# A change to a kernel

A Trainium2 kernel in raw Bass. Each change is traced through the code before it is run; then its result is given, and at the end why.

## The inputs

The reference program's inputs, by name, type and shape:

~~~text
x: float32 [8, 64, 256]
ctx_1024: float32 [8, 1024, 256]
mask_BxSxS2_ik1: int32 [8, 64, 1024]
L0_xattn_w_q: float32 [256, 256]
L0_xattn_w_k: float32 [256, 256]
L0_xattn_w_v: float32 [256, 256]
L0_xattn_w_o: float32 [256, 256]
L0_xattn_b_q: float32 [256]
L0_xattn_b_k: float32 [256]
L0_xattn_b_v: float32 [256]
L0_xattn_b_o: float32 [256]
L0_attn_log_dt: float32 [256, 1]
L0_attn_inv_w_real: float32 [256, 16]
L0_attn_w_imaginary: float32 [256, 16]
L0_attn_B: float32 [256, 16, 2]
L0_attn_P: float32 [1, 256, 16, 2]
L0_attn_C: float32 [256, 16, 2]
L0_attn_D: float32 [256]
L0_ffn_keys: float32 [16, 256]
L0_ffn_w1: float32 [16, 1024, 256]
L0_ffn_b1: float32 [16, 1024]
L0_ffn_w2: float32 [16, 256, 1024]
L0_ffn_b2: float32 [16, 256]
L0_ffn_rw: float32 [16, 256]
L0_ffn_rb: float32 [16]
L1_xattn_gamma: float32 [256]
L1_xattn_beta: float32 [256]
L1_attn_W_in: float32 [1024, 256]
L1_attn_W_out: float32 [256, 512]
L1_attn_W_sB: float32 [16, 512]
L1_attn_W_sC: float32 [16, 512]
L1_attn_W_sD1: float32 [128, 512]
L1_attn_W_sD2: float32 [512, 128]
L1_attn_conv_w: float32 [512, 1, 4]
L1_attn_conv_b: float32 [512]
L1_attn_A_param: float32 [512, 16]
L1_attn_D_param: float32 [512]
L1_ffn_gate_w: float32 [8, 256]
L1_ffn_wg: float32 [8, 128, 256]
L1_ffn_wu: float32 [8, 128, 256]
L1_ffn_wd: float32 [8, 256, 128]
L1_ffn_sg: float32 [128, 256]
L1_ffn_su: float32 [128, 256]
L1_ffn_sd: float32 [256, 128]
~~~

## The kernel

This version passes the check below. Parts that the changes do not touch are left out, as marked.

~~~python
from contextlib import ExitStack
import concourse.bass as bass
import numpy as np
from concourse import mybir
F32 = mybir.dt.float32
F32R = mybir.dt.float32r
I32 = mybir.dt.int32
ACT = mybir.ActivationFunctionType
ALU = mybir.AluOpType
AX = mybir.AxisListType
P = 128
B, S, D = 8, 64, 256
KEYS = 1024
TOK = B * S
TC = TOK // P
# ... lines 16 to 19 left out
PAIRS, PAIR_W = HPC // 2, 2 * DH
EPS = 1e-5
NSTATE, MODES = 16, 5
# ... lines 23 to 26 left out
DI, DISCR, KER = 512, 128, 4
CC = DI // P
# ... lines 29 to 32 left out
GS = 2
GROUPS = NSTATE // GS
FB = 3
# ... lines 36 to 42 stand in the diff
STAGE_AT, PHASE_AT, PLAN_END = 51 * 1024, 83 * 1024, 207 * 1024
def columns(widths):
    at, out = 0, {}
    for name, width in widths:
        out[name] = (at, at + width)
        at += width
    return out, at
FIRST, FIRST_W = columns([("wq", DC * 2 * D), ("bq", STACKS), ("wk", DC * D), ("bk", DC), ("wv", DC * D)])
TABLE, TABLE_W = columns([
    ("ident", P), ("quad", 4), ("pick", PAIR_W), ("before0", E0 * E0),
    ("before1", ROUTED1 * ROUTED1), ("ar", MODES), ("ai", MODES), ("cr", MODES), ("ci", MODES),
    ("alpha", B * MODES), ("beta", B * MODES), ("ones", P), ("minus_half", TC), ("minus_one", DC * MODES)])
LATER, LATER_W = columns([
# ... lines 56 to 61 left out
def part(tile, layout, name):
    a, b = layout[name]
    return tile[:, a:b]
class Order:
    def __init__(self, eng, sem):
        self.eng, self.sem, self.count = eng, sem, 0
    def mark(self, ins):
        self.count += 1
        ins.then_inc(self.sem, 1)
    def settle(self):
        self.eng.wait_ge(self.sem, self.count)
# ... lines 73 to 78 stand in the diff
    shape[axis] = n
    return ap.broadcast_to(shape)
def build(nc, d, out):
    ctx = ExitStack()
    with ctx:
        names = set()
        def sem(name):
            assert name not in names
            names.add(name)
            return ctx.enter_context(nc.semaphore(name))
        base = -(-nc.sbuf_base // 64) * 64
        place = {"common": base, "stage": base + STAGE_AT, "phase": base + PHASE_AT}
        ends = {"common": place["stage"], "stage": place["phase"], "phase": base + PLAN_END}
        def sb(region, name, shape, dt=F32):
            width = int(np.prod(shape[1:])) * 4
            at = place[region]
            place[region] = at + -(-width // 64) * 64
            assert place[region] <= ends[region], (name, region, place[region] - ends[region])
            return nc.alloc_sbuf_tensor_at(name, shape, dt, offset=at)
        first = sb("common", "first", [P, FIRST_W])
        table = sb("common", "table", [P, TABLE_W])
        later = sb("common", "later", [P, LATER_W])
        rows = sb("common", "rows", [P, ROWS_W])
        b2 = sb("common", "b2", [E0, D])
        X = sb("common", "X", [P, TC, D])
        xn = sb("common", "xn", [P, TC, D])
        xnT = sb("common", "xnT", [P, DC, TOK])
        stats = sb("common", "stats", [P, TC, 6])
        moments = sb("common", "moments", [P, TC, 2])
        vareps = sb("common", "vareps", [P, TC])
        rstd = sb("common", "rstd", [P, TC])
        taps = sb("common", "taps", [P, B, DC])
        key_sum = sb("common", "key_sum", [P, DC, E0])
# ... lines 112 to 117 stand in the diff
        place["stage"] = base + STAGE_AT
        ctx_hi, ctx_lo = [], []
        for k in range(2):
            ctx_hi.append(sb("stage", f"ctx_hi{k}", [P, DC, KEYS], F32R))
            ctx_lo.append(sb("stage", f"ctx_lo{k}", [P, DC, KEYS], F32R))
        top = place["phase"]
        ctx_raw = sb("phase", "ctx_raw", [P, DC, KEYS])
        w_kv = [[sb("phase", f"w_{n}_{part_of}", [P, DC, D], F32R) for part_of in ("hi", "lo")] for n in "kv"]
        k_stack = sb("phase", "k_stack", [P, STACKS, KEYS], F32R)
        V = sb("phase", "V", [P, KC, D])
        probs = [sb("phase", f"probs{k}", [P, KEYS]) for k in range(2)]
        probsT = [sb("phase", f"probsT{k}", [P, KC, PAIRS, P]) for k in range(DC)]
        q_part = [sb("phase", f"q_{n}", [P, STACKS, TOK], F32R) for n in ("hi", "lo")]
        q_stack = [sb("phase", f"q_stack_{n}", [P, STACKS, 4, S], F32R) for n in ("hi", "lo")]
        negmax_raw = [sb("phase", f"negmax_raw{k}", [P, 1]) for k in range(2)]
        negmax = [sb("phase", f"negmax{k}", [P, 1]) for k in range(2)]
        sums = [sb("phase", f"sums{k}", [P, PAIRS]) for k in range(DC)]
        inv_sums = [sb("phase", f"inv_sums{k}", [P, PAIRS]) for k in range(DC)]
        inv_diag = sb("phase", "inv_diag", [P, PAIRS, P])
        own = sb("phase", "own", [P, 2, S])
        attn = sb("phase", "attn", [P, DC, P])
        s4 = {n: sb("phase", "s4_" + n, [P, DC * NSTATE]) for n in ("wr", "wi", "ew")}
        s4v = sb("phase", "s4_v", [P, 7, DC * NSTATE])
        s4t = sb("phase", "s4_t", [P, DC * NSTATE])
        s4g = [sb("phase", f"s4_g{k}", [P, MODES, DC * NSTATE]) for k in range(6)]
        s4p = sb("phase", "s4_p", [P, 8, MODES * DC, NSTATE])
        s4s = sb("phase", "s4_s", [P, 14, MODES, DC])
        s4dt = sb("phase", "s4_dt", [P, DC])
        s4l = [sb("phase", f"s4_l{k}", [P, B, DC, MODES]) for k in range(2)]
        place["phase"] = top
        conv = [sb("phase", f"conv{k}", [P, DC, TOK]) for k in range(2)]
        w_hi, w_lo = [], []
        for k in range(2):
            w_hi.append(sb("phase", f"w_hi{k}", [P, EW], F32R))
            w_lo.append(sb("phase", f"w_lo{k}", [P, EW], F32R))
        x_hi = sb("phase", "x_hi", [P, DC, TOK], F32R)
        x_lo = sb("phase", "x_lo", [P, DC, TOK], F32R)
        h_full = [sb("phase", f"h_full{k}", [P, TOK]) for k in range(2)]
        h_hi = [sb("phase", f"h_hi{k}", [P, TOK], F32R) for k in range(4)]
        h_lo = [sb("phase", f"h_lo{k}", [P, TOK], F32R) for k in range(4)]
        logits = sb("phase", "logits", [P, TC, E0])
        squares = sb("phase", "squares", [P, D])
        sumsq = sb("phase", "sumsq", [P, TC])
        above = sb("phase", "above", [P, TC, E0, E0])
        tied = sb("phase", "tied", [P, TC, E0, E0])
        rank = sb("phase", "rank", [P, TC, E0])
        best = sb("phase", "best", [P, TC])
        gate = sb("phase", "gate", [P, TC, E0])
        gateT = sb("phase", "gateT", [E0, TC, P])
        place["phase"] = top
        place["stage"] = base + STAGE_AT
        mask = [sb("phase", f"mask{k}", [P, KEYS], I32) for k in range(2)]
        ctxT2, ctxN2 = [], []
        for p in range(TC):
            ctxT2.append(sb("phase" if p else "stage", f"ctxT2{p}", [P, 2, DC, KEYS]))
            ctxN2.append(sb("phase" if p else "stage", f"ctxN2{p}", [P, 2, KC, D]))
        probs2 = [sb("phase", f"probs2{k}", [P, KEYS]) for k in range(2)]
        probsT2 = sb("phase", "probsT2", [P, KC, P])
# ... lines 176 to 197 stand in the diff
        f_lo = [sb("phase", f"f_lo{k}", [P, 3 * D], F32R) for k in range(FB)]
        x1_hi = sb("phase", "x1_hi", [P, DC, TOK], F32R)
        x1_lo = sb("phase", "x1_lo", [P, DC, TOK], F32R)
        act_f = [sb("phase", f"act_f{k}", [P, TOK]) for k in range(FB)]
        hid_f = [sb("phase", f"hid_f{k}", [P, TOK]) for k in range(FB)]
        hid_hi = [sb("phase", f"hid_hi{k}", [P, TOK], F32R) for k in range(FB)]
        hid_lo = [sb("phase", f"hid_lo{k}", [P, TOK], F32R) for k in range(FB)]
        logits1 = sb("phase", "logits1", [P, TC, ROUTED1])
        above1 = sb("phase", "above1", [P, TC, ROUTED1, ROUTED1])
        tied1 = sb("phase", "tied1", [P, TC, ROUTED1, ROUTED1])
        rank1 = sb("phase", "rank1", [P, TC, ROUTED1])
        best1 = sb("phase", "best1", [P, TC])
        gate1 = sb("phase", "gate1", [P, TC, E1])
        banks = ctx.enter_context(nc.psum_tensor("banks", [P, 8, 512], F32))
        def pb(i):
            return banks[:, i, :] if isinstance(i, int) else banks[:, bass.ds(i, 1), :].rearrange("p a n -> p (a n)")
        def two(i):
            return banks[:, 2 * i:2 * i + 2, :].rearrange("p a n -> p (a n)")
        loaded = {n: sem("loaded_" + n) for n in ("x", "first", "table", "later", "rows", "b2")}
# ... lines 217 to 219 left out
        dve_step, pool_step = sem("dve_step"), sem("pool_step")
# ... lines 221 to 248 left out
        turned2, left2_ready, right2_ready, mixed_done = (sem(n) for n in ("turned2", "left2_ready", "right2_ready", "mixed_done"))
        mixed_taken = sem("mixed_taken")
# ... lines 251 to 265 stand in the diff
        out1_done = sem("out1_done")
        wf_loaded = [sem(f"wf_loaded{k}") for k in range(FB)]
# ... lines 268 to 274 left out
        def piece_at(b, step, last=False):
# ... lines 276 to 278 left out
        def _(sp):
            sp.dma_start(X[:], d["x"].rearrange("(c p) n -> p c n", p=P)).then_inc(loaded["x"], 16)
# ... lines 281 to 284 left out
            sp.dma_start(later[:], d["later"]).then_inc(loaded["later"], 16)
            sp.dma_start(b2[:], d["b2"]).then_inc(loaded["b2"], 16)
            with sp.Fori(0, B - 1) as n:
                sp.wait_ge(ctx_lo_ready, DC * n + DC)
                sp.dma_start(ctx_raw[:], d["ctxT"][bass.ds(n + 1, 1)].rearrange("a p c n -> p (a c) n")).then_inc(ctx_loaded, 16)
# ... lines 290 to 322 left out
            sp.dma_start(out.rearrange("(c p) n -> p c n", p=P), X[:]).then_inc(stored, 16)
            sp.wait_ge(stored, 16)
        @block.gpsimd
        def _(pool):
            order = Order(pool, pool_step)
# ... lines 328 to 474 left out
                nc.gpsimd.tensor_tensor(taps[:, 0, :], taps[:, 0, :], part(later, LATER, "D"), add).then_inc(taps_ready, 1)
# ... lines 476 to 532 left out
            nc.gpsimd.tensor_scalar(key_sq[:], key_sq[:], -1.0, 0.0, ALU.mult, ALU.add).then_inc(keys_ready, 1)
# ... lines 534 to 552 left out
                rstd_of_pair(p)
                rstd_of(5, p)
# ... lines 555 to 591 stand in the diff
                    nc.gpsimd.tensor_tensor(f_lo[k][:], wf[k][:], f_hi[k][:].bitcast(F32), ALU.subtract).then_inc(f_lo_ready, 1)
            for t in range(TC):
                rstd_of(6, t)
            split_low1(0)
            with pool.Fori(1, E1 // FB) as n:
                split_low1(n)
        @block.scalar
        def _(act):
            def transposed(k):
                act.wait_ge(xt_done, 2 * k - 1)
                nc.scalar.activation(xnT[:, 0, :], pb(0), ACT.Copy).then_inc(xt0_ready, 1)
            def token_high(k, in_banks, to, ready, low_ready):
                for c in range(DC):
                    act.wait_ge(xt_done, 2 * k - 1 + c)
                    nc.scalar.activation(to[:, c, :], pb(in_banks[c]), ACT.Copy).then_inc(ready, 1)
                act.wait_ge(low_ready, 1)
                nc.scalar.activation(xnT[:, 0, :], pb(in_banks[0]), ACT.Copy).then_inc(xt0_ready, 1)
            def context_high(b, k):
                act.wait_ge(ctx_loaded, 16 * b + 16)
                for c in range(DC):
                    nc.scalar.activation(ctx_hi[k][:, c, :], ctx_raw[:, c, :], ACT.Copy).then_inc(ctx_hi_ready, 1)
            def key_piece(piece, c, half, bank=4):
                act.wait_ge(proj_done, piece)
                for g in range(2):
                    at = slice(64 * g, 64 * g + 64)
                    nc.scalar.activation(k_stack[at, DC * c + g, half * 512:(half + 1) * 512], pb(bank)[at, :], ACT.Identity,
                                         bias=part(first, FIRST, "bk")[at, c:c + 1]).then_inc(k_hi_ready, 1)
# ... lines 619 to 635 left out
            def second_half(b, i):
                c, j = divmod(i, PAIRS)
                act.wait_ge(t_done, 16 * b + 2 * i + 2)
                nc.scalar.activation(probsT[c][:, KC // 2:KC, j, :], pb(6).rearrange("p (k n) -> p k n", n=P),
                                     ACT.Copy).then_inc(pt1_ready, 1)
# ... lines 641 to 652 left out
            act.wait_ge(loaded["later"], 16)
            nc.scalar.activation(s4dt[:], part(later, LATER, "log_dt"), ACT.Exp).then_inc(s4_exp, 1)
# ... lines 655 to 672 left out
            for c in range(DC):
                act.wait_ge(conv_ready, c + 1)
                nc.scalar.activation(conv[1][:, c, :], conv[0][:, c, :], ACT.Silu).then_inc(silu_ready, 1)
            def gelu(e, u):
# ... lines 677 to 680 left out
                nc.scalar.activation(h_full[u % 2][:], pb(u % 2), ACT.Gelu,
                                     bias=part(later, LATER, "b1")[:, bass.ds(UNITS * e + u, 1)]).then_inc(gelu_done, 1)
            def pair_of_experts(n, is_first, is_last):
                for k in range(2):
                    e = 2 * n + k
                    for u in range(UNITS):
# ... lines 687 to 695 left out
                        if is_first and k == 1 and u == 0:
                            act.wait_ge(centred, 1)
                            nc.scalar.activation(gate[:], logits[:], ACT.Exp).then_inc(gate_exp, 1)
# ... lines 699 to 708 left out
            nc.scalar.activation(xnT[:, :, 0:P], pb(7)[:, 0:DC * P].rearrange("p (c n) -> p c n", c=DC), ACT.Copy).then_inc(early_ready, 1)
            act.wait_ge(xt_done, 7)
            nc.scalar.activation(xnT[:, 0, P:TOK], pb(4)[:, P:TOK], ACT.Copy).then_inc(xt0_ready, 1)
# ... lines 712 to 728 left out
            early = slice(0, TOK - P)
            act.wait_ge(early_turned, 2)
            for c in range(DC):
                nc.scalar.activation(xnT[:, c, early], pb(c)[:, early], ACT.Copy).then_inc(early_ready, 1)
            act.wait_ge(xt_done, 9)
            nc.scalar.activation(xnT[:, 0, TOK - P:TOK], pb(0)[:, TOK - P:TOK], ACT.Copy).then_inc(xt0_ready, 1)
# ... lines 735 to 745 stand in the diff
                if m >= 2:
                    silu_a(m - 2)
# ... lines 748 to 753 stand in the diff
                act.wait_ge(abs_ready, m + 1)
                nc.scalar.activation(drive[:, m, :], drive[:, m, :], ACT.Exp, scale=-1.0).then_inc(exp_soft, 1)
            for m in range(CC):
                act.wait_ge(step_done, m + 1)
                nc.scalar.activation(drive[:, m, :], pb(2 + m), ACT.Abs, bias=part(later, LATER, "d_param")[:, m:m + 1])\
                    .then_inc(abs_ready, 1)
# ... lines 760 to 762 left out
            act.wait_ge(bc_done, 1)
            nc.scalar.activation(bc[0:2 * NSTATE, :], pb(6)[0:2 * NSTATE, :], ACT.Copy).then_inc(bc_hi_ready, 1)
            act.wait_ge(exp_soft, CC)
            for m in range(CC):
                nc.scalar.activation(drive[:, m, :], drive[:, m, :], ACT.Ln, bias=ones[:, 0:1]).then_inc(soft_ready, 1)
            def rows_of_b(g):
# ... lines 769 to 806 stand in the diff
                    act.wait_ge(down1_done, FB * n + (k + 1))
                nc.scalar.activation(f_hi[k][:], wf[k][:], ACT.Copy).then_inc(f_hi_ready, 1)
# ... lines 809 to 812 left out
            def expert1(n, k, last=False):
                act.wait_ge(gu_done, FB * n + (k + 1))
                act.wait_ge(gu_free, FB * n + (k + 1))
                nc.scalar.activation(act_f[k][:], pb(2 * k), ACT.Silu).then_inc(silu1_ready, 1)
# ... lines 817 to 821 left out
                nc.scalar.activation(hid_hi[k][:], hid_f[k][:], ACT.Copy).then_inc(hid_hi_ready, 1)
            expert1(0, 0)
            act.wait_ge(centred1, 1)
            nc.scalar.activation(logits1[:], logits1[:], ACT.Exp).then_inc(gate1_exp, 1)
# ... lines 826 to 832 left out
        def _(dve):
            order = Order(dve, dve_step)
            def norm_stats(k, t):
                nc.vector.bn_stats(stats[:, t, :], X[:, t, :]).then_inc(stats_ready, 1)
# ... lines 837 to 842 left out
            def norm_tile(k, t):
                dve.wait_ge(rstd_ready, norm_of(k, t))
                nc.vector.tensor_scalar(xn[:, t, :], X[:, t, :], moments[:, t, 0:1], rstd[:, t:t + 1],
                                        ALU.subtract, ALU.mult).then_inc(xn_ready, 1)
# ... lines 847 to 858 left out
            def token_low(k, in_banks, high, high_ready, to, ready):
                for c in range(DC):
                    dve.wait_ge(high_ready, c + 1)
                    nc.vector.tensor_tensor(to[:, c, :], pb(in_banks[c]), high[:, c, :].bitcast(F32), ALU.subtract).then_inc(ready, 1)
# ... lines 863 to 868 left out
            nc.vector.tensor_tensor(X[:], X[:], over(part(rows, ROWS, "bo"), TC, 1), ALU.add).then_inc(tile_added, 1)
# ... lines 870 to 875 left out
            def key_piece(k_piece, c, half, bank=4):
                cols = slice(half * 512, (half + 1) * 512)
                for g in range(2):
                    at, to = slice(64 * g, 64 * g + 64), slice(64 - 64 * g, 128 - 64 * g)
# ... lines 880 to 911 left out
            def add_tile(n):
                dve.wait_ge(out_done, n + 1)
                dve.wait_ge(tile_added, n + 1)
                to = X[:, n, :] if isinstance(n, int) else X[:, bass.ds(n, 1), :].rearrange("p t n -> p (t n)")
# ... lines 916 to 1064 left out
            dve.sem_inc(x_updated, 1)
# ... lines 1066 to 1069 left out
            def greatest(p):
# ... lines 1071 to 1077 left out
                nc.vector.tensor_scalar(stat2[:, p, 0:1], stat2[:, p, 0:1], -1.0 / 16, None, ALU.mult).then_inc(max2_ready, 1)
# ... lines 1079 to 1083 left out
            def normalise(p):
# ... lines 1085 to 1091 left out
                nc.vector.scalar_tensor_tensor(scaled, raw, moments[:, p, 0:1], part(rows, ROWS, "gamma"),
                                               ALU.subtract, ALU.mult).then_inc(mixed_taken, 1)
# ... lines 1094 to 1110 left out
            order.settle()
            dve.sem_inc(x_updated, 1)
# ... lines 1113 to 1115 left out
            nc.vector.tensor_copy(xnT[:, 1, TOK - P:TOK], pb(1)[:, TOK - P:TOK]).then_inc(xt1_ready, 1)
            conv_w = part(later, LATER, "conv_w").rearrange("p (c k) -> p c k", c=CC)
# ... lines 1118 to 1124 stand in the diff
                        order.step(ins)
                    else:
                        ins.then_inc(conv1_ready, 1)
            nc.vector.tensor_tensor(two_hot[:], ident[0:4 * NSTATE, 0:2 * NSTATE], ident[0:4 * NSTATE, 2 * NSTATE:4 * NSTATE],
                                    ALU.add).then_inc(two_hot_ready, 1)
            d_param = part(later, LATER, "d_param")
# ... lines 1131 to 1143 stand in the diff
                    nc.vector.tensor_copy(Cbc[:, GS * g + s, :], pb(6 + s)).then_inc(Cbc_ready[s], 1)
            for m in range(CC):
                step_part(m)
# ... lines 1147 to 1198 stand in the diff
            last.then_inc(x_updated, 1)
            dve.wait_ge(x_updated, 5)
            layer_norm(6)
            dve.sem_inc(gu_free, FB)
            token_low(6, X1_BANKS, x1_hi, x1_hi_ready, x1_lo, x1_lo_ready)
            def centre_logits():
                dve.wait_ge(logits1_done, 1)
                raw_logits = pb(6)[:, 0:TC * ROUTED1].rearrange("p (t e) -> p t e", t=TC)
                order.step(nc.vector.tensor_reduce(best1[:], raw_logits, AX.X, ALU.max))
                nc.vector.tensor_tensor(logits1[:], raw_logits, over(best1[:], ROUTED1, 2), ALU.subtract).then_inc(centred1, 1)
                nc.vector.memset(gate1[:], 1.0).then_inc(gate1_ready, 1)
            def route():
# ... lines 1211 to 1216 left out
                nc.vector.tensor_tensor(gate1[:, :, 0:ROUTED1], logits1[:], rank1[:], ALU.mult).then_inc(gate1_ready, 1)
                dve.wait_ge(gate1_ready, 2)
            def hidden1(n, k):
                dve.wait_ge(silu1_ready, FB * n + (k + 1))
                dve.wait_ge(down1_done, FB * n + (k + 1))
                nc.vector.tensor_tensor(hid_f[k][:], act_f[k][:], pb(2 * k + 1), ALU.mult).then_inc(hid_ready, 1)
                dve.wait_ge(hid_ready, FB * n + (k + 1))
                dve.sem_inc(gu_free, 1)
# ... lines 1225 to 1245 left out
            dve.sem_inc(combined1, 1)
# ... lines 1247 to 1259 left out
            dve.sem_inc(x_updated, 1)
        @block.tensor
        def _(pe):
            def mm(o, lhsT, rhs, start, stop):
                return nc.tensor.matmul(o, lhsT, rhs, start=start, stop=stop)
# ... lines 1265 to 1314 left out
            def weigh(b, c, q):
# ... lines 1316 to 1324 left out
                for kc in (2 * q, 2 * q + 1):
                    for j in range(PAIRS):
                        at = c * P + PAIR_W * j
# ... lines 1328 to 1534 left out
            w_sd1, w_sbc = weights(later, LATER, "w_sd1", CC), weights(later, LATER, "w_sbc", CC)
            def project_low(m):
                pe.wait_ge(a_silu, m + 1)
# ... lines 1538 to 1545 left out
            project_low(3).then_inc(low_done, 1)
            project_bc(2)
            pe.wait_ge(low_ready, 1)
            w_sd2 = part(later, LATER, "w_sd2")
            for m in range(CC):
# ... lines 1551 to 1564 stand in the diff
                return mm(o, two_hot[:, row:row + 1].broadcast_to([4 * NSTATE, P]), bc[:], True, True)
            def broadcast_b(g):
                for s in range(GS):
                    if g:
                        pe.wait_ge(Bbc_ready[s], g)
                    broadcast(GS * g + s, pb(s)).then_inc(Bbc_done, 1)
            def broadcast_c(g):
                for s in range(GS):
# ... lines 1573 to 1618 stand in the diff
                pe.wait_ge(f_lo_ready, FB * n + (k + 1))
                pe.wait_ge(gu_free, FB * n + (k + 1))
                for g in range(2):
                    w = [[of[k][:, (g * DC + c) * P:(g * DC + c + 1) * P] for c in range(DC)] for of in (f_hi, f_lo)]
                    last = three(pb(2 * k + g), w, [[of[:, c, :] for c in range(DC)] for of in (x1_hi, x1_lo)])
# ... lines 1624 to 1640 left out
            pe.sem_inc(down1_done, FB)
# ... lines 1642 to 1682 left out
def _layouts(x, ctx_1024, mask_BxSxS2_ik1, **w):
# ... lines 1684 to 1711 left out
    row = np.concatenate([g["L0_xattn_b_v"], g["L0_xattn_b_o"], g["L1_xattn_gamma"], g["L1_xattn_beta"], g["L0_ffn_rb"]])
# ... lines 1713 to 1734 left out
~~~

## The check

Each version is built for the chip and then run in the instruction-level simulator with its race detector on. The run must end, and the outputs must be finite and agree with the reference within bounds. A version can fail by a data race, a semaphore race, a deadlock, NaN or inf, wrong values, a read of memory that it has not written, or a refusal by the build. The simulator fills memory that was never written with NaN and refuses most reads of bytes that still belong to an earlier tile.

## Change 1, to the kernel above

~~~diff
--- before.py
+++ after.py
@@ -36,7 +36,11 @@
 LAYERS = 6
 Q_BANKS, FIRST_BANKS = (2, 3, 5, 6), (4, 7)
 KEYS_AT, VALUES_AT, NEXT_KEYS_AT = (0, 2), (1, 3, 5, 7), (4, 6)
-G_BANKS, EARLY_B, EARLY_C = (3, 4, 5, 0), 4, 3
+HALF = TOK // 2
+NB = S // 2
+UNITS1 = CC * GROUPS
+G_BANKS, EARLY_C = (3, 0, 1, 0), 2
+MIX_BANKS, Y_BANKS = (4, 5), (2, 3)
 EARLY_IN = 1
 X_BANKS, X1_BANKS = (6, 7), (4, 5)
 STACKS = D // 64
@@ -73,6 +77,10 @@
     def step(self, ins):
         self.mark(ins)
         self.settle()
+def halves(ap):
+    return ap.rearrange("p (b e c) -> p b e c", b=B, e=2)
+def natural(ap):
+    return ap.rearrange("p (b c e) -> p b e c", b=B, e=2)
 def over(ap, n, axis):
     ap = ap.unsqueeze(axis)
     shape = list(ap.shape)
@@ -112,6 +120,7 @@
         key_sq = sb("common", "key_sq", [P, DC, E0])
         stat2 = sb("common", "stat2", [P, TC, 4])
         exp_a = sb("common", "exp_a", [P, CC * NSTATE])
+        exp_2a = sb("common", "exp_2a", [P, CC * NSTATE])
         ident = part(table, TABLE, "ident")
         ones = part(table, TABLE, "ones")
         raw = [sb("stage", f"raw{k}", [P, EW]) for k in range(2)]
@@ -176,22 +185,34 @@
         mask += [sb("phase", f"mask{p}", [P, KEYS], I32) for p in range(2, TC)]
         place["phase"] = top
         place["stage"] = base + STAGE_AT
+        conv_at = place["phase"]
         Bbc = sb("phase", "Bbc", [P, NSTATE, TOK])
         Cbc = sb("phase", "Cbc", [P, NSTATE, TOK])
+        after_rows = place["phase"]
+        place["phase"] = conv_at
         a_pad = sb("phase", "a_pad", [P, CC, B, S + KER - 1])
+        conv_acc = sb("phase", "conv_acc", [P, CC, TOK])
+        place["phase"] = after_rows
         aT = sb("phase", "aT", [P, CC, TOK])
         gT = sb("phase", "gT", [P, CC, TOK])
         delta = sb("phase", "delta", [P, CC, TOK])
         drive = sb("phase", "drive", [P, CC, TOK])
-        hidden = [sb("phase", f"hidden{k}", [P, GS, TOK]) for k in range(2)]
+        held = [sb("phase", f"held{k}", [P, GS, HALF]) for k in range(2)]
+        diag1 = sb("phase", "diag1", [P, NSTATE, P])
         gated_sum = sb("phase", "gated_sum", [P, TOK])
+        assert FIRST_W >= NSTATE * P
+        diag = [nc.alloc_sbuf_tensor_at("diag0", [P, NSTATE, P], F32, offset=base), diag1]
         bc = sb("stage", "bc", [4 * NSTATE, TOK], F32R)
         two_hot = sb("stage", "two_hot", [4 * NSTATE, 2 * NSTATE], F32R)
         lowT = sb("stage", "lowT", [P, TOK])
         acc = lowT
-        decay = [sb("stage", f"decay{k}", [P, GS, TOK]) for k in range(2)]
+        decay = [sb("stage", f"decay{k}", [P, GS, HALF]) for k in range(2)]
         inject = [sb("stage", f"inject{k}", [P, GS, TOK]) for k in range(2)]
         shown = [sb("stage", f"shown{k}", [P, GS, TOK]) for k in range(2)]
+        c_rows = sb("stage", "c_rows", [NSTATE, HALF])
+        cb_rows = sb("stage", "cb_rows", [NSTATE, HALF])
+        cb_all = sb("stage", "cb_all", [P, HALF])
+        passed = [sb("stage", f"passed{k}", [P, HALF]) for k in range(2)]
         wf = [sb("phase", f"wf{k}", [P, 3 * D]) for k in range(FB)]
         place["phase"] = top
         f_hi = [sb("phase", f"f_hi{k}", [P, 3 * D], F32R) for k in range(FB)]
@@ -251,15 +272,16 @@
         early_turned, early_ready = sem("early_turned"), sem("early_ready")
         expa_ready, pads_ready, ag_done, a_ready, g_ready = (sem(n) for n in ("expa_ready", "pads_ready", "ag_done", "a_ready", "g_ready"))
         conv1_ready, a_silu, bc_done, bc_ready = (sem(n) for n in ("conv1_ready", "a_silu", "bc_done", "bc_ready"))
-        low_done, low_ready, step_done, abs_ready, soft_ready, drive_ready = (
-            sem(n) for n in ("low_done", "low_ready", "step_done", "abs_ready", "soft_ready", "drive_ready"))
-        soft_taken, relu_ready, inject_free, step_taken = (
-            sem(n) for n in ("soft_taken", "relu_ready", "inject_free", "step_taken"))
+        low_done, low_ready, step_done, abs_ready, soft_ready = (
+            sem(n) for n in ("low_done", "low_ready", "step_done", "abs_ready", "soft_ready"))
+        soft_taken, relu_ready, weights_ready, passed_ready = (
+            sem(n) for n in ("soft_taken", "relu_ready", "weights_ready", "passed_ready"))
+        cb_ready, diag_built, mixed = (sem(n) for n in ("cb_ready", "diag_built", "mixed"))
         Bbc_done, Cbc_done = (sem(n) for n in ("Bbc_done", "Cbc_done"))
         Bbc_ready = [sem(f"Bbc{s}_ready") for s in range(GS)]
         Cbc_ready = [sem(f"Cbc{s}_ready") for s in range(GS)]
-        decay_ready, inject_ready, scanned, shown_ready, shown_used, y_ready, gated_ready = (
-            sem(n) for n in ("decay_ready", "inject_ready", "scanned", "shown_ready", "shown_used", "y_ready", "gated_ready"))
+        decay_ready, inject_ready, scanned, shown_ready, shown_used, gated_ready = (
+            sem(n) for n in ("decay_ready", "inject_ready", "scanned", "shown_ready", "shown_used", "gated_ready"))
         gates_done = sem("gates_done")
         bc_hi_ready, two_hot_ready, first_tap, exp_soft, projected = (
             sem(n) for n in ("bc_hi_ready", "two_hot_ready", "first_tap", "exp_soft", "projected"))
@@ -555,37 +577,24 @@
             pool.wait_ge(x_updated, 4)
             nc.gpsimd.memset(a_pad[:, :, :, 0:KER - 1], 0.0).then_inc(pads_ready, 1)
             for k in range(2):
-                last = nc.gpsimd.memset(decay[k][:].rearrange("p g (b s) -> p (g b) s", s=S)[:, :, 0:1], 0.0)
+                nc.gpsimd.memset(decay[k][:].rearrange("p g (b c) -> p (g b) c", c=NB)[:, :, 0:1], 0.0)
+                last = nc.gpsimd.memset(shown[k][:].rearrange("p g (b n) -> p (g b) n", b=B)[:, :, 0:1], 0.0)
             last.then_inc(pads_ready, 1)
-            def chunk_of(tile, m):
-                return tile[:].rearrange("p c n -> p (c n)")[:, bass.ds(m * TOK, TOK)]
-            def injected(m, first_chunk, last=False):
+            pool.wait_ge(expa_ready, 1)
+            nc.gpsimd.tensor_tensor(diag[0][:], over(ident, NSTATE, 1), over(exp_a[:, 0:NSTATE], P, 2), ALU.mult)\
+                .then_inc(pads_ready, 1)
+            for m in range(CC):
                 for g in range(GROUPS):
-                    if first_chunk:
+                    n = GROUPS * m + g
+                    if m == 0:
                         for ready in Bbc_ready:
                             pool.wait_ge(ready, g + 1)
-                        pool.wait_ge(drive_ready, 1)
-                    if g >= 2 or not first_chunk:
-                        pool.wait_ge(scanned, GROUPS * m + (g - 1))
-                        pool.sem_inc(inject_free, 1)
+                    if g == 0:
+                        pool.wait_ge(weights_ready, 2 * m + 1)
+                    if n >= 2:
+                        pool.wait_ge(mixed, n - 1)
                     nc.gpsimd.tensor_tensor(inject[g % 2][:], Bbc[:, GS * g:GS * (g + 1), :],
-                                            over(chunk_of(drive, m), GS, 1), ALU.mult).then_inc(inject_ready, 1)
-                    if g == GROUPS // 2 and not last:
-                        step_end(m + 1)
-            def step_end(m):
-                pool.wait_ge(soft_ready, CC)
-                pool.wait_ge(relu_ready, CC)
-                nc.gpsimd.tensor_tensor(chunk_of(delta, m), chunk_of(delta, m), chunk_of(drive, m), ALU.add).then_inc(soft_taken, 1)
-                pool.wait_ge(soft_taken, m + 1)
-                pool.sem_inc(step_taken, 1)
-                nc.gpsimd.tensor_tensor(chunk_of(drive, m), chunk_of(delta, m), chunk_of(aT, m), ALU.mult).then_inc(drive_ready, 1)
-                pool.wait_ge(drive_ready, m + 1)
-                pool.sem_inc(step_taken, 1)
-            pool.wait_ge(a_silu, CC)
-            injected(0, True)
-            with pool.Fori(1, CC - 1) as m:
-                injected(m, False)
-            injected(CC - 1, False, True)
+                                            over(drive[:, m, :], GS, 1), ALU.mult).then_inc(inject_ready, 1)
             def split_low1(n):
                 for k in range(FB):
                     pool.wait_ge(f_hi_ready, FB * n + (k + 1))
@@ -735,11 +744,11 @@
             act.wait_ge(pads_ready, 2)
             def silu_a(m):
                 act.wait_ge(conv1_ready, m + 1)
-                nc.scalar.activation(aT[:, m, :], hidden[m // 2][:, m % 2, :], ACT.Silu).then_inc(a_silu, 1)
+                nc.scalar.activation(halves(aT[:, m, :]), natural(conv_acc[:, m, :]), ACT.Silu).then_inc(a_silu, 1)
             conv_w = part(later, LATER, "conv_w").rearrange("p (c k) -> p c k", c=CC)
             for m in range(CC):
                 act.wait_ge(ag_done, m + 1)
-                nc.scalar.activation(hidden[m // 2][:, m % 2, :], pb(2 + m), ACT.Identity, scale=conv_w[:, m, KER - 1:KER],
+                nc.scalar.activation(conv_acc[:, m, :], pb(2 + m), ACT.Identity, scale=conv_w[:, m, KER - 1:KER],
                                      bias=part(later, LATER, "conv_b")[:, m:m + 1]).then_inc(first_tap, 1)
                 nc.scalar.activation(a_pad[:, m, :, KER - 1:], pb(2 + m).rearrange("p (b s) -> p b s", b=B), ACT.Copy)\
                     .then_inc(a_ready, 1)
@@ -748,6 +757,7 @@
             for m in range(CC - 2, CC):
                 silu_a(m)
             nc.scalar.activation(exp_a[:], part(later, LATER, "a_param"), ACT.Exp, scale=-1.0).then_inc(expa_ready, 1)
+            nc.scalar.activation(exp_2a[:], part(later, LATER, "a_param"), ACT.Exp, scale=-2.0).then_inc(expa_ready, 1)
             act.wait_ge(low_done, 1)
             nc.scalar.activation(lowT[:], pb(7), ACT.Copy).then_inc(low_ready, 1)
             def exp_of_step(m):
@@ -769,38 +779,42 @@
                 for s in range(GS):
                     act.wait_ge(Bbc_done, GS * g + s + 1)
                     nc.scalar.activation(Bbc[:, GS * g + s, :], pb(s), ACT.Copy).then_inc(Bbc_ready[s], 1)
-            def decays(m, first_chunk):
-                for g in range(GROUPS):
-                    if g == 0:
-                        act.wait_ge(drive_ready, m + 1)
-                    if g >= 2 or not first_chunk:
-                        act.wait_ge(scanned, GROUPS * m + (g - 1))
-                    row = delta[:, m, :] if first_chunk else delta[:, bass.ds(m, 1), :].rearrange("p c n -> p (c n)")
-                    for s in range(GS):
-                        last = nc.scalar.activation(
-                            decay[g % 2][:, s, :].rearrange("p (b s) -> p b s", b=B)[:, :, 1:S],
-                            row.rearrange("p (b s) -> p b s", b=B)[:, :, 1:S], ACT.Copy,
-                            scale=exp_a[:, bass.ds(NSTATE * m + (GS * g + s), 1)])
-                    last.then_inc(decay_ready, 1)
-                    if first_chunk and g == 0:
-                        for early in range(2, EARLY_B):
-                            rows_of_b(early)
-                    if first_chunk and EARLY_C <= g + 1 < GROUPS:
-                        act.wait_ge(Cbc_done, GS * (g + 1) + 2)
-                        nc.scalar.activation(Cbc[:, GS * (g + 1) + 1, :], pb(7), ACT.Copy).then_inc(Cbc_ready[1], 1)
-                    if first_chunk and g and g + EARLY_B - 1 < GROUPS:
-                        rows_of_b(g + EARLY_B - 1)
-                    if first_chunk and g > GROUPS - CC:
-                        silu_g(g - (GROUPS - CC + 1))
+            def decays(m, g):
+                n = GROUPS * m + g
+                if g == 0:
+                    act.wait_ge(weights_ready, 2 * m + 2)
+                if n >= 2:
+                    act.wait_ge(scanned, n - 1)
+                dd = halves(delta[:, m, :])[:, :, 1, 1:NB]
+                for s in range(GS):
+                    at = NSTATE * m + GS * g + s
+                    last = nc.scalar.activation(decay[g % 2][:, s, :].rearrange("p (b c) -> p b c", b=B)[:, :, 1:NB], dd, ACT.Copy,
+                                                scale=exp_2a[:, at:at + 1])
+                last.then_inc(decay_ready, 1)
+            def diagonal(m, s):
+                at = NSTATE * m + s
+                nc.scalar.activation(diag[m % 2][:, s, :], ident, ACT.Copy, scale=exp_a[:, at:at + 1]).then_inc(diag_built, 1)
             def silu_g(m):
                 act.wait_ge(gates_done, m + 1)
-                nc.scalar.activation(gT[:, m, :], pb(G_BANKS[m]), ACT.Silu).then_inc(g_ready, 1)
-            act.wait_ge(expa_ready, 1)
+                nc.scalar.activation(halves(gT[:, m, :]), natural(pb(G_BANKS[m])), ACT.Silu).then_inc(g_ready, 1)
+            act.wait_ge(expa_ready, 2)
             rows_of_b(1)
-            decays(0, True)
-            silu_g(CC - 1)
-            with act.Fori(1, CC) as m:
-                decays(m, False)
+            for m in range(CC):
+                for g in range(GROUPS):
+                    decays(m, g)
+                    if m == 0 and g + 2 < GROUPS:
+                        rows_of_b(g + 2)
+                        act.wait_ge(Cbc_done, GS * (g + 2) + 2)
+                        nc.scalar.activation(Cbc[:, GS * (g + 2) + 1, :], pb(7), ACT.Copy).then_inc(Cbc_ready[1], 1)
+                    if m == 0 and g == 5:
+                        silu_g(0)
+                    if m == 1 and g in (2, 4, 6):
+                        silu_g(g // 2)
+                    if m + 1 < CC and 1 <= g < 7:
+                        if g == 1 and m:
+                            act.wait_ge(shown_used, GROUPS * m)
+                        for s in range(3 * (g - 1), min(3 * g, NSTATE)):
+                            diagonal(m + 1, s)
             def split_high1(n, k, in_loop=True):
                 act.wait_ge(wf_loaded[k], 16 * n + 16)
                 if in_loop:
@@ -1118,7 +1132,7 @@
             for m in range(CC):
                 dve.wait_ge(first_tap, m + 1)
                 dve.wait_ge(a_ready, m + 1)
-                y = hidden[m // 2][:, m % 2, :].rearrange("p (b s) -> p b s", b=B)
+                y = conv_acc[:, m, :].rearrange("p (b s) -> p b s", b=B)
                 for k in range(KER - 1):
                     ins = nc.vector.scalar_tensor_tensor(y, a_pad[:, m, :, k:k + S], conv_w[:, m, k:k + 1], y, ALU.mult, ALU.add)
                     if k < KER - 2:
@@ -1131,13 +1145,29 @@
             def step_part(m):
                 dve.wait_ge(abs_ready, m + 1)
                 nc.vector.tensor_scalar(delta[:, m, :], pb(2 + m), d_param[:, m:m + 1], 0.0, ALU.add, ALU.max).then_inc(relu_ready, 1)
-            def first_step_end(m):
+            def step_sum(m):
                 dve.wait_ge(soft_ready, m + 1)
                 dve.wait_ge(relu_ready, m + 1)
                 nc.vector.tensor_tensor(delta[:, m, :], delta[:, m, :], drive[:, m, :], ALU.add).then_inc(soft_taken, 1)
-                dve.wait_ge(soft_taken, m + 1)
+            def step_drive(m):
+                dve.wait_ge(soft_taken, 2 * m + 1)
                 dve.wait_ge(a_silu, m + 1)
-                nc.vector.tensor_tensor(drive[:, m, :], delta[:, m, :], aT[:, m, :], ALU.mult).then_inc(drive_ready, 1)
+                nc.vector.tensor_tensor(drive[:, m, :], delta[:, m, :], aT[:, m, :], ALU.mult).then_inc(soft_taken, 1)
+            def step_weights(m):
+                dve.wait_ge(soft_taken, 2 * m + 2)
+                w, d = halves(drive[:, m, :]), halves(delta[:, m, :])
+                nc.vector.tensor_tensor(w[:, :, 0, :], w[:, :, 0, :], d[:, :, 1, :], ALU.mult).then_inc(weights_ready, 1)
+            def step_pairs(m):
+                dve.wait_ge(weights_ready, 2 * m + 1)
+                d = halves(delta[:, m, :])
+                nc.vector.tensor_tensor(d[:, :, 1, :], d[:, :, 0, :], d[:, :, 1, :], ALU.mult).then_inc(weights_ready, 1)
+            def step_passed(m):
+                dve.wait_ge(cb_ready, 2)
+                if m >= 2:
+                    dve.wait_ge(shown_used, GROUPS * (m - 1))
+                nc.vector.tensor_tensor(passed[m % 2][:].rearrange("p (b c) -> p b c", b=B),
+                                        cb_all[:].rearrange("p (b c) -> p b c", b=B), halves(aT[:, m, :])[:, :, 0, :], ALU.mult)\
+                    .then_inc(passed_ready, 1)
             def rows_of_c(g):
                 for s in range(GS if g < EARLY_C else 1):
                     dve.wait_ge(Cbc_done, GS * g + s + 1)
@@ -1147,52 +1177,83 @@
             dve.wait_ge(bc_hi_ready, 1)
             nc.vector.tensor_tensor(bc[2 * NSTATE:4 * NSTATE, :], pb(6)[0:2 * NSTATE, :], bc[0:2 * NSTATE, :].bitcast(F32),
                                     ALU.subtract).then_inc(bc_ready, 1)
-            first_step_end(0)
+            dve.wait_ge(bc_done, 2)
+            order.step(nc.vector.tensor_copy(c_rows[:], pb(3)[0:NSTATE, 0:HALF]))
+            nc.vector.tensor_tensor(cb_rows[:].rearrange("p (b c) -> p b c", b=B), halves(pb(6)[0:NSTATE, :])[:, :, 0, :],
+                                    c_rows[:].rearrange("p (b c) -> p b c", b=B), ALU.mult).then_inc(cb_ready, 1)
+            step_sum(0)
+            step_drive(0)
+            step_weights(0)
+            step_pairs(0)
             for s in range(GS):
                 dve.wait_ge(Bbc_done, s + 1)
                 nc.vector.tensor_copy(Bbc[:, s, :], pb(s)).then_inc(Bbc_ready[s], 1)
             for g in range(EARLY_C):
                 rows_of_c(g)
-            def chunk(tile, m):
-                return tile[:, m, :] if isinstance(m, int) else tile[:, bass.ds(m, 1), :].rearrange("p c n -> p (c n)")
-            def gated(m, last=False):
-                dve.wait_ge(y_ready, m + 1)
-                if not isinstance(m, int) or m:
-                    dve.wait_ge(gated_ready, 2 * m)
-                nc.vector.scalar_tensor_tensor(acc[:], chunk(aT, m), d_param[:, bass.ds(m, 1)], pb(m + 2),
+            dve.wait_ge(bc_done, 3)
+            nc.vector.tensor_copy(cb_all[:], pb(3)[:, HALF:TOK]).then_inc(cb_ready, 1)
+            step_passed(0)
+            def gated_begin(m):
+                dve.wait_ge(shown_used, GROUPS * (m + 1))
+                if m:
+                    dve.wait_ge(gated_ready, 4 * m)
+                y = pb(Y_BANKS[m % 2])
+                to, a, d = halves(acc[:]), halves(aT[:, m, :]), halves(delta[:, m, :])
+                nc.vector.tensor_tensor(to[:, :, 0, :], y[:, 0:HALF].rearrange("p (b c) -> p b c", b=B), d[:, :, 0, :], ALU.mult)\
+                    .then_inc(gated_ready, 1)
+                nc.vector.scalar_tensor_tensor(to[:, :, 1, :], a[:, :, 1, :], d_param[:, m:m + 1],
+                                               y[:, HALF:TOK].rearrange("p (b c) -> p b c", b=B), ALU.mult, ALU.add)\
+                    .then_inc(gated_ready, 1)
+            def gated_end(m):
+                to, a = halves(acc[:]), halves(aT[:, m, :])
+                dve.wait_ge(gated_ready, 4 * m + 2)
+                nc.vector.scalar_tensor_tensor(to[:, :, 0, :], a[:, :, 0, :], d_param[:, m:m + 1], to[:, :, 0, :],
                                                ALU.mult, ALU.add).then_inc(gated_ready, 1)
-                dve.wait_ge(gated_ready, 2 * m + 1)
-                if last:
-                    dve.wait_ge(projected, CC)
+                dve.wait_ge(gated_ready, 4 * m + 3)
                 dve.wait_ge(g_ready, m + 1)
-                nc.vector.tensor_tensor(gated_sum[:], acc[:], chunk(gT, m), ALU.mult).then_inc(gated_ready, 1)
-            def states(m, first_chunk):
+                if m:
+                    dve.wait_ge(projected, m + 1)
+                nc.vector.tensor_tensor(natural(gated_sum[:]), halves(acc[:]), halves(gT[:, m, :]), ALU.mult).then_inc(gated_ready, 1)
+            for m in range(CC):
                 for g in range(GROUPS):
-                    dve.wait_ge(decay_ready, GROUPS * m + (g + 1))
-                    dve.wait_ge(inject_ready, GROUPS * m + (g + 1))
-                    if g >= 2 or not first_chunk:
-                        dve.wait_ge(shown_ready, GROUPS * m + (g - 1))
-                    nc.vector.tensor_tensor_scan(hidden[g % 2][:].rearrange("p g n -> p (g n)"),
+                    n = GROUPS * m + g
+                    dve.wait_ge(decay_ready, n + 1)
+                    dve.wait_ge(mixed, n + 1)
+                    if n >= 2:
+                        dve.wait_ge(shown_ready, n - 1)
+                    nc.vector.tensor_tensor_scan(held[g % 2][:].rearrange("p g n -> p (g n)"),
                                                  decay[g % 2][:].rearrange("p g n -> p (g n)"),
-                                                 inject[g % 2][:].rearrange("p g n -> p (g n)"),
-                                                 0.0, ALU.mult, ALU.add).then_inc(scanned, 1)
-                    dve.wait_ge(scanned, GROUPS * m + (g + 1))
-                    if first_chunk:
+                                                 pb(MIX_BANKS[g % 2]), 0.0, ALU.mult, ALU.add).then_inc(scanned, 1)
+                    dve.wait_ge(scanned, n + 1)
+                    if m == 0:
                         for ready in Cbc_ready:
                             dve.wait_ge(ready, g + 1)
-                    if g >= 2 or not first_chunk:
-                        dve.wait_ge(shown_used, GROUPS * m + (g - 1))
-                    nc.vector.tensor_tensor(shown[g % 2][:], hidden[g % 2][:], Cbc[:, GS * g:GS * (g + 1), :], ALU.mult)\
-                        .then_inc(shown_ready, 1)
-                    if first_chunk and EARLY_C <= g + 2 < GROUPS:
+                    if n >= 2:
+                        dve.wait_ge(shown_used, n - 1)
+                    of = held[g % 2][:].rearrange("p g (b c) -> p (g b) c", b=B)
+                    to = shown[g % 2][:].rearrange("p g (b e c) -> p (g b) e c", b=B, e=2)
+                    c = Cbc[:, GS * g:GS * (g + 1), :].rearrange("p g (b e c) -> p (g b) e c", b=B, e=2)
+                    nc.vector.tensor_tensor(to[:, :, 0, 1:NB], of[:, :, 0:NB - 1], c[:, :, 0, 1:NB], ALU.mult)
+                    nc.vector.tensor_tensor(to[:, :, 1, :], of, c[:, :, 1, :], ALU.mult).then_inc(shown_ready, 1)
+                    if m == 0 and EARLY_C <= g + 2 < GROUPS:
                         rows_of_c(g + 2)
-                    if g == 2 and not first_chunk:
-                        dve.wait_ge(projected, m)
-                        gated(m - 1)
-            states(0, True)
-            with dve.Fori(1, CC) as m:
-                states(m, False)
-            gated(CC - 1, True)
+                    if m + 1 < CC:
+                        if g == 1:
+                            step_sum(m + 1)
+                        if g == 2:
+                            step_drive(m + 1)
+                        if g == 3:
+                            step_weights(m + 1)
+                        if g == 4:
+                            step_pairs(m + 1)
+                        if g == 5:
+                            step_passed(m + 1)
+                    if m and g == 2:
+                        gated_begin(m - 1)
+                    if m and g == 3:
+                        gated_end(m - 1)
+            gated_begin(CC - 1)
+            gated_end(CC - 1)
             for h in range(2):
                 dve.wait_ge(out1_done, h + 1)
                 last = nc.vector.tensor_copy(X[:, 2 * h:2 * h + 2, :], pb(6 + h).rearrange("p (t n) -> p t n", t=2))
@@ -1551,14 +1612,19 @@
                 pe.wait_ge(a_ready, m + 1)
                 mm(pb(2 + m), w_sd2[:, m * P:(m + 1) * P], lowT[:], True, True).then_inc(step_done, 1)
             project_bc(3).then_inc(bc_done, 1)
+            pe.wait_ge(relu_ready, 2)
+            for m in range(CC):
+                last = mm(pb(3)[0:NSTATE, 0:HALF].rearrange("p (b c) -> p b c", b=B), w_sbc[:, m, NSTATE:2 * NSTATE],
+                          halves(aT[:, m, :])[:, :, 0, :], m == 0, m == CC - 1)
+            last.then_inc(bc_done, 1)
             def project_gate(m):
-                if G_BANKS[m] >= 2:
-                    pe.wait_ge(relu_ready, G_BANKS[m] - 1)
+                if m == 0:
+                    pe.wait_ge(cb_ready, 2)
                 else:
                     pe.wait_ge(Bbc_ready[G_BANKS[m]], GROUPS)
+                if m == CC - 1:
+                    pe.wait_ge(g_ready, 2)
                 project_in(pb(G_BANKS[m]), CC + m).then_inc(gates_done, 1)
-            for m in range(CC - 1):
-                project_gate(m)
             pe.wait_ge(bc_ready, 1)
             pe.wait_ge(two_hot_ready, 1)
             def broadcast(row, o):
@@ -1573,46 +1639,80 @@
                     if g:
                         pe.wait_ge(Cbc_ready[s], g)
                     broadcast(NSTATE + GS * g + s, pb(6 + s)).then_inc(Cbc_done, 1)
+            def even(ap):
+                return halves(ap)[:, :, 0, :]
+            def odd(ap):
+                return halves(ap)[:, :, 1, :]
+            def mix_pairs(m, g):
+                n = GROUPS * m + g
+                pe.wait_ge(inject_ready, n + 1)
+                if g == 0:
+                    if m:
+                        pe.wait_ge(diag_built, NSTATE * m)
+                    else:
+                        pe.wait_ge(pads_ready, 3)
+                        pe.wait_ge(relu_ready, CC)
+                if n >= 2:
+                    pe.wait_ge(scanned, n - 1)
+                for s in range(GS):
+                    o = pb(MIX_BANKS[g % 2])[:, s * HALF:(s + 1) * HALF].rearrange("p (b c) -> p b c", b=B)
+                    mm(o, diag[m % 2][:, GS * g + s, :], even(inject[g % 2][:, s, :]), True, False)
+                    last = mm(o, ident, odd(inject[g % 2][:, s, :]), False, True)
+                last.then_inc(mixed, 1)
             def sum_states(m, g):
-                pe.wait_ge(shown_ready, GROUPS * m + (g + 1))
+                n = GROUPS * m + g
+                pe.wait_ge(shown_ready, n + 1)
+                if g == 0 and m >= 2:
+                    pe.wait_ge(gated_ready, 4 * (m - 2) + 2)
+                y = [pb(Y_BANKS[m % 2])[:, e * HALF:(e + 1) * HALF].rearrange("p (b c) -> p b c", b=B) for e in range(2)]
                 for s in range(GS):
-                    last = mm(pb(m + 2), ident, shown[g % 2][:, s, :], g == 0 and s == 0, g == GROUPS - 1 and s == GS - 1)
+                    ends = g == GROUPS - 1 and s == GS - 1
+                    mm(y[0], diag[m % 2][:, GS * g + s, :], even(shown[g % 2][:, s, :]), g == 0 and s == 0, False)
+                    if ends:
+                        pe.wait_ge(passed_ready, m + 1)
+                        mm(y[0], ident, passed[m % 2][:].rearrange("p (b c) -> p b c", b=B), False, False)
+                    last = mm(y[1], ident, odd(shown[g % 2][:, s, :]), False, ends)
                 last.then_inc(shown_used, 1)
-                if g == GROUPS - 1:
-                    pe.wait_ge(shown_used, GROUPS * (m + 1))
-                    pe.sem_inc(y_ready, 1)
             w_out = weights(later, LATER, "w_out", CC).rearrange("p c n -> p (c n)")
             def project_out1(m, last):
-                pe.wait_ge(gated_ready, 2 * m + 2)
+                pe.wait_ge(gated_ready, 4 * m + 4)
                 for t in range(TC):
                     done = mm(pb(6 + t // 2)[:, (t % 2) * D:(t % 2 + 1) * D], gated_sum[:, t * P:(t + 1) * P],
-                              w_out[:, bass.ds(m * D, D)], False, last and t % 2 == 1)
+                              w_out[:, m * D:(m + 1) * D], False, last and t % 2 == 1)
                     if last and t % 2:
                         done.then_inc(out1_done, 1)
                 if not last:
                     done.then_inc(projected, 1)
-            for g in range(EARLY_B):
+            broadcast_b(0)
+            pe.wait_ge(cb_ready, 1)
+            broadcast_c(0)
+            for g in range(1, EARLY_C):
                 broadcast_b(g)
-                if g < EARLY_C:
-                    broadcast_c(g)
-            for g in range(GROUPS):
-                if g + EARLY_B < GROUPS:
-                    broadcast_b(g + EARLY_B)
-                if g == GROUPS - EARLY_B + 1:
-                    project_gate(CC - 1)
-                if g + EARLY_C < GROUPS:
-                    broadcast_c(g + EARLY_C)
-                sum_states(0, g)
-            for ready in Cbc_ready:
-                pe.wait_ge(ready, GROUPS)
-            for t in range(TC):
-                last = mm(pb(6 + t // 2)[:, (t % 2) * D:(t % 2 + 1) * D], ident, X[:, t, :], t % 2 == 0, False)
-            last.then_inc(projected, 1)
-            with pe.Fori(1, CC) as m:
+                broadcast_c(g)
+            mm(pb(3)[:, HALF:TOK], ones[0:NSTATE, :], cb_rows[:], True, True).then_inc(bc_done, 1)
+            mix_pairs(0, 0)
+            for m in range(CC):
                 for g in range(GROUPS):
+                    n = GROUPS * m + g
+                    if m == 0 and g + 2 < GROUPS:
+                        broadcast_b(g + 2)
+                    if n + 1 < UNITS1:
+                        mix_pairs((n + 1) // GROUPS, (n + 1) % GROUPS)
+                    if m == 0 and g + 2 < GROUPS:
+                        broadcast_c(g + 2)
+                    if m == 0 and g == 2:
+                        project_gate(0)
+                    if m == 1 and g in (1, 3, 5):
+                        project_gate((g + 1) // 2)
                     sum_states(m, g)
-                    if g == 3:
+                    if m and g == 5:
                         project_out1(m - 1, False)
+                if m == 0:
+                    for ready in Cbc_ready:
+                        pe.wait_ge(ready, GROUPS)
+                    for t in range(TC):
+                        last = mm(pb(6 + t // 2)[:, (t % 2) * D:(t % 2 + 1) * D], ident, X[:, t, :], t % 2 == 0, False)
+                    last.then_inc(projected, 1)
             project_out1(CC - 1, True)
             transpose_tokens(6, in_banks=X1_BANKS)
             def gate_up(n, k):
~~~

### Trace

1. Hunks in order.
- Constants: HALF=256, NB=32, UNITS1=32, G_BANKS (3,0,1,0), EARLY_C=2, MIX_BANKS (4,5), Y_BANKS (2,3).
- Views `halves` and `natural`.
- SBUF: `exp_2a`; `a_pad` and `conv_acc` laid over Bbc; `held`, `diag1`; `diag0` laid over `first`; `c_rows`, `cb_rows`, `cb_all`, `passed`.
- Semaphores: `weights_ready`, `passed_ready`, `cb_ready`, `diag_built`, `mixed` replace four.
- Pool: memsets, diag0, 32 unrolled injects.
- ACT: conv into `conv_acc`, decays from pair products, diagonals, gates.
- DVE: step functions, half-length scan from PSUM, shown, gated.
- PE: C·B product, `mix_pairs`, `sum_states`, reordered broadcasts and gates.

2. Is the pairing right? `halves(aT)` takes `natural(conv_acc)`, so each batch holds 32 even tokens, then 32 odd. Delta, drive and bc come from aT by column-wise work and keep that order. An odd state needs e²·d0·d1·h + e·d1·w0·B0 + w1·B1. `exp_2a` uses scale -2.0, `step_pairs` makes d0·d1, `step_weights` makes w0·d1, and diag supplies e. An even output is d0·(Σ e·C0·h + (C0·B0)·a0); `passed` is the last term and `gated_begin` multiplies by d0, which `step_pairs` leaves intact. `natural(gated_sum)` restores token order. The algebra agrees.

3. Space. Stage: bc 2K, two_hot 128 B, lowT 2K, decay 4K, inject 8K, shown 8K, three row tiles 3K and passed 2K, about 29.1K of 32K. Phase: 64K rows + 32K + held 4K + diag1 8K + gated_sum 2K = 110K, then wf 9K, 119K of 124K. Common grows by 256 B; its total cannot be formed. FIRST_W is 1024+4+512+2+512=2054, against 2048 asserted.

4. Do the overlays clash? `a_pad` (8576 B) and `conv_acc` (8192 B) lie under Bbc rows 0 to 8. Bbc is first written after `Bbc_done`, behind `bc_ready`; bc needs every aT chunk, which needs `a_silu`, the last reader of `conv_acc`, and that needs the DVE taps. `diag0` is written after `x_updated` 4, when the layer-0 projections in `first` are over. `wf` begins at 110K instead of about 114.4K, and so also covers part of `probs2[1]`; its load wait is left out. It already covered `probsT2`, which follows `probs2` in use, and later masks.

5. Who fills the first columns? Pool zeroes decay at c=0 and shown at even c=0; ACT writes decay 1:32 and DVE writes shown even 1:32. ACT passes `pads_ready` 2 before its decays, and scan and PE follow from it. The third increment, diag0, follows `expa_ready`, itself issued after ACT's wait of 2, so it cannot meet that wait. No unwritten column is read.

6. Bank 3 at the start. PE waits `relu_ready` 2, and relu 1 itself waits on ACT's Abs, so bank 3 is free. DVE waits `bc_done` 2 and settles `c_rows`, then `cb_rows` reads one PSUM input, pb(6), and raises `cb_ready` 1. Before `broadcast_c(0)` overwrites pb(6), PE has `pe.wait_ge(cb_ready, 1)`. The ones-matmul raises `bc_done` 3; DVE copies `cb_all` and raises `cb_ready` 2, which gate 0 awaits before overwriting bank 3.

7. Could sum_states(1,0) overwrite gate 0 in bank 3 before `silu_g(0)` reads it? It waits `shown_ready` 9, so scan 8, so `decay_ready` 9; that ACT work is issued after silu_g(0), and the Trainium skill's PSUM page calls ScalarE's queue strict FIFO. Closed. Gate 1 in bank 0 and gate 2 in bank 1 wait `Bbc_ready` 8; gate 3 in bank 0 waits `g_ready` 2, the reader of gate 1.

8. Accumulation bits. In `mix_pairs`, s=0 starts and adds, then s=1 starts and adds. The Trainium skill's PSUM page says a start clears the whole bank's bits but not its data; group 0 is already finished. In `sum_states`, only y[0] starts at g=0, so y[1]'s clear bits cause an overwrite first and addition later. `passed` adds at the end. Both sums are right.

9. Slots, by hand. n=0 and 1 need no reuse wait. n=2: Pool awaits `mixed` 1, ACT and PE `scanned` 1, DVE `shown_ready` 1 for held and `shown_used` 1 for shown; each names unit 0, the former owner of that slot. n=17 names unit 15 and n=31 unit 29 likewise. Mix bank 4 first waits `relu_ready` 4, clearing step bank 4; bank 5 is cleared by the same wait.

10. Chunk turnover. `diagonal(m+1)` writes 3 per group for g=1..5 and 1 at g=6: 16, matching `NSTATE * m`. For m≥1 it awaits `shown_used` 8m, the end of chunk m-1, which used that diag slot. `passed[m%2]` awaits `shown_used` 8(m-1), its last reader. Y bank 2 at m=2 awaits `gated_ready` 2, both begin reads; m=3 awaits 6. `gated_end(1)` awaits `projected` 2: the X matmul and `project_out1(0)`.

11. Can it hang? PE before unit 0: broadcast_b(0) is copied by DVE, broadcast_c(0) follows `cb_ready`, and pair 1 follows those copies. At m=0 g=0, ACT needs `Cbc_done` 6, behind mix unit 1, which needs only inject 2. At m=0 g=7, mix(1,0) needs 16 diagonals, ready after ACT's g=6, and `weights_ready` 3 from DVE g=3. At m=1, ACT g=1 awaits `shown_used` 8, the end of PE's chunk 0. silu_g(1) after g=2 awaits a gate PE issues in g=1; silu_g(3) after g=6 awaits one from g=5. Final `gated_end(3)` needs `projected` 4, issued at m=3 g=5. No cycle.

12. DVE same-engine hazards: sum, drive, weights and pairs wait on `relu_ready` m+1, `soft_taken` 2m+1, 2m+2 and `weights_ready` 2m+1; shown waits `scanned` n+1; gated uses 4m+2 and 4m+3. The VectorE page's stale-read warning is met by these waits. The first shown multiply has no increment of its own, but its follower on DVE's FIFO raises `shown_ready`.

13. After the loop, f_hi covers Bbc rows 0 to 4. ACT's last decay awaits `scanned` 30, implying `mixed` 30, so Pool's injects through g=5 are complete. Operands: scan and tensor_tensor each take at most one PSUM input, Pool none; the matmuls this change adds are F32.

14. No fault emerged. The riskiest new access is bank 3's sharing by the C product, cb_all, gate 0 and y of chunk 1; `cb_ready` 2 and the `decay_ready` 9 chain close it. Remaining doubt lies in the unseen wf wait and the common total. The forecast is a pass.

Verdict before the run: it passes the check (chance of passing: 77 in 100).

### Result

The version passed the check. It also gave the right result on a Trainium2 chip.

## Why change 1 passed

A near version failed with a data race:

~~~text
PsumBankConflict: PSUM bank conflict (core 0): DVE READ(banks) and the earlier PE WRITE(banks) both use PSUM bank 6, partitions 0-31, and nothing orders them: the earlier instruction is PE instruction #4463 and engine DVE is only synchronized with PE instructions through #4460.
Prior Instruction I-6831 :  PE Matmult out=[dt.float32@banks_set+3072:[[4096, 128], [1, 512]]] in=[dt.float32r@bc_170_set:[[512, 64], [1, 512]], dt.float32r@two_hot_171_set+16:[[32, 64], [0, 128]]] start_tensor_calc=True stop_tensor_calc=True tile_size=(64, 128) tile_position=(0, 0)  update:S[Cbc_done]++1
[cut]
~~~

From that version to this one:

~~~diff
--- before.py
+++ after.py
@@ -1671,5 +1671,5 @@
                     if ends:
                         pe.wait_ge(passed_ready, m + 1)
-                        mm(y[0], ident, passed[m % 2][:].rearrange("p (b c) -> p b c", b=B), False, True)
+                        mm(y[0], ident, passed[m % 2][:].rearrange("p (b c) -> p b c", b=B), False, False)
                     last = mm(y[1], ident, odd(shown[g % 2][:, s, :]), False, ends)
                 last.then_inc(shown_used, 1)
@@ -1684,8 +1684,10 @@
                 if not last:
                     done.then_inc(projected, 1)
-            for g in range(EARLY_C):
+            broadcast_b(0)
+            pe.wait_ge(cb_ready, 1)
+            broadcast_c(0)
+            for g in range(1, EARLY_C):
                 broadcast_b(g)
                 broadcast_c(g)
-            pe.wait_ge(cb_ready, 1)
             mm(pb(3)[:, HALF:TOK], ones[0:NSTATE, :], cb_rows[:], True, True).then_inc(bc_done, 1)
             mix_pairs(0, 0)
~~~

The near version broke at PSUM bank 6, which first holds the projected B and C rows. DVE reads the B rows late: after `dve.wait_ge(bc_done, 2)` it copies `c_rows` from bank 3, then multiplies `halves(pb(6)[0:NSTATE, :])` into `cb_rows` and raises `cb_ready`. PE's `broadcast_c(0)` overwrites the same bank.

In this version `pe.wait_ge(cb_ready, 1)` stands between `broadcast_b(0)` and `broadcast_c(0)`. The older wait on `bc_ready` covers DVE's earlier subtraction from pb(6), not this late read.

The near version put the `cb_ready` wait after the whole broadcast loop, though still before the ones matmul. Its message prints the PE write: offset 3072 is 6 × 512, bank 6; `two_hot` column 16 is NSTATE; the update is `Cbc_done`. That is the first matmul of `broadcast_c(0)`. The DVE reader is cut off; likely it is the `cb_rows` multiply, whose partitions 0 to 15 lie in the named 0-31.

The rule comes from the message: two engines on one bank and the same partitions need an order. The Trainium skill's PSUM page agrees, per bank and 32-partition quadrant, and says the hardware does not arbitrate. The near version on a chip: not run.

The trace in hindsight. The forecast was right. Step 6 decided it: it named the late read of pb(6) for `cb_rows` and quoted the `cb_ready` 1 wait ahead of `broadcast_c(0)`, the order the near version lacked. Step 14 instead ranked bank 3's sharing as riskiest; the near run broke at bank 6. Step 4 rested on left-out lines for the `wf` load wait, and step 3 left the common total unformed. The passing build and simulator run settle the space doubt and show no race on `wf` in the simulator. The chip run gave the right result.

To carry over. When a change adds a late read of a PSUM bank that another engine soon overwrites, check that the writer waits for that read, on its own semaphore or through a chain of waits that follows it, before its first write, not merely before it consumes the read's result.
